# A change to a kernel

A Trainium2 kernel in raw Bass. Each change is traced through the code before it is run; then its result is given, and at the end why.

## The kernel

This version passes the check below. Parts that the changes do not touch are left out, as marked.

~~~python
import numpy as np
import concourse.bass as bass
from concourse import mybir
from contextlib import ExitStack
def build_block(nc, x, wq, wk, wv, wproj, q_w, k_w, sub_w, ffn_w, ffn_ws, ffn_xs, out):
    f32, f32r, bf16 = mybir.dt.float32, mybir.dt.float32r, mybir.dt.bfloat16
    i32, u8 = mybir.dt.int32, mybir.dt.uint8
    ALU, ACT, AX = mybir.AluOpType, mybir.ActivationFunctionType, mybir.AxisListType
    P = 128
    T, C = x.shape[0], x.shape[1]
    D = q_w.shape[0]
    H = wq.shape[1] // D
    NT = T // P
    KT = C // P
    NPAIR = NT // 2
    EPS = 1e-5
    SCALE = float(D) ** -0.5
    BIG = 1e30
    E4M3_MAX = 448.0
    ORDER = [3, 4, 2, 5, 1, 6, 0, 7]
    GROUPS = [sorted(ORDER[:4], reverse=True), sorted(ORDER[4:], reverse=True)]
    RANK = {i: (g, GROUPS[g].index(i)) for g in range(2) for i in GROUPS[g]}
    CHUNKS = [[(j, min(j + 4, i + 1)) for j in range(0, i + 1, 4)] for i in ORDER]
    CHUNK0 = [sum(len(c) for c in CHUNKS[:s]) for s in range(NT + 1)]
    CPH = CHUNK0[NT]
    WIDE = 4
    NEEDS = [max(ORDER[:s + 1]) // 2 + 1 for s in range(NT)]
    def past(eng, sem, count):
        if not isinstance(count, int) or count > 0:
            eng.wait_ge(sem, count)
    ctx = ExitStack()
    with ctx:
        def sb(name, shape, dt=f32):
            return ctx.enter_context(nc.sbuf_tensor(name, shape, dt))
        def pb(name, shape, dt=f32):
            return ctx.enter_context(nc.psum_tensor(name, shape, dt))
        def sem(name):
            return ctx.enter_context(nc.semaphore(name))
        ident = sb("ident", [P, P])
        ident_b = sb("ident_b", [P, P], bf16)
        minus_half = sb("minus_half", [P, NT])
        slopes = sb("slopes", [P, H])
        dist = sb("dist", [P, T])
        acc = sb("acc", [P, NT, C])
        xT_hi = sb("xT_hi", [P, KT, T], f32r)
        xT_lo = sb("xT_lo", [P, KT, T], f32r)
        w_raw = sb("w_raw", [P, 2, KT, 3 * D])
        w_hi = sb("w_hi", [P, 2, KT, 3 * D], f32r)
        w_lo = sb("w_lo", [P, 2, KT, 3 * D], f32r)
        wp_raw = sb("wp_raw", [P, 2, C])
        wp_hi = sb("wp_hi", [P, 2, C], f32r)
        wp_lo = sb("wp_lo", [P, 2, C], f32r)
        stage = sb("stage", [P, 2, 2, 3 * D])
        squares = sb("squares", [P, 2, 2 * D])
        qk_ms = sb("qk_ms", [P, 2, 4])
        qk_r = sb("qk_r", [P, 2, 4])
        qk_n = sb("qk_n", [P, 2, 2, 2, D])
        turned = sb("turned", [P, 2, 4 * P])
        qk_raw = sb("qk_raw", [P, 2, 4 * P])
        passed = [nc.dram_tensor(f"passed{b}", (P, 4 * P), f32, kind="Internal").ap() for b in range(2)]
        qT_hi = sb("qT_hi", [P, 2, T], f32r)
        qT_lo = sb("qT_lo", [P, 2, T], f32r)
        kT_hi = sb("kT_hi", [P, 2, T], f32r)
        kT_lo = sb("kT_lo", [P, 2, T], f32r)
        v_hi = sb("v_hi", [P, 2, NT, D], f32r)
        v_lo = sb("v_lo", [P, 2, NT, D], f32r)
        bias = sb("bias", [P, 2, T])
        probs = sb("probs", [P, 2, T])
        neg_max = sb("neg_max", [P, 2, NT])
        row_sum = sb("row_sum", [P, 2, 2, 4])
        pT_hi = [sb(f"pT_hi{g}", [P, WIDE, 4 * P], f32r) for g in range(2)]
        pT_lo = [sb(f"pT_lo{g}", [P, WIDE, 4 * P], f32r) for g in range(2)]
        pT_hi_far = [sb(f"pT_hi_far{g}", [P, GROUPS[g][0] + 1 - WIDE, 2 * P], f32r) for g in range(2)]
        pT_lo_far = [sb(f"pT_lo_far{g}", [P, GROUPS[g][0] + 1 - WIDE, 2 * P], f32r) for g in range(2)]
        yT_hi = sb("yT_hi", [P, 2, 4 * P], f32r)
        yT_lo = sb("yT_lo", [P, 2, 4 * P], f32r)
        y_raw = sb("y_raw", [P, 2, 4 * P])
        y_sq = sb("y_sq", [P, 4 * P])
        y_ms = sb("y_ms", [P, 2, 4])
        y_el2 = sb("y_el2", [P, 2, 4])
        y_r = sb("y_r", [P, 2, 4])
        q_col = sb("q_col", [P, 4])
        stats = sb("stats", [P, NT, 6])
        mean_var = sb("mean_var", [P, NT, 2])
        rstd = sb("rstd", [P, NT])
        xs_b = sb("xs_b", [P, 1], bf16)
        ffn_s = sb("ffn_s", [P, 4])
        w8 = sb("w8", [P, KT, C], mybir.dt.from_np(np.dtype("uint8")))
        wb = sb("wb", [P, KT, C], bf16)
        w8T = sb("w8T", [P, KT, C], bf16)
        xqT = sb("xqT", [P, KT, P], bf16)
        x_u = sb("x_u", [P, KT * P])
        x_m = sb("x_m", [P, KT * P])
        score_big = pb("score_big", [P, 1024])
        score_small = pb("score_small", [P, 512])
        pT_ps = [pb(f"pT_ps{b}", [P, 512]) for b in range(2)]
        yT_ps = pb("yT_ps", [P, 512])
        qkv_ps = pb("qkv_ps", [P, 512])
        misc = pb("misc", [P, 512])
        x_loaded = [sem(f"x_loaded{n}") for n in range(4)]
        small_loaded = sem("small_loaded")
        w8_loaded = sem("w8_loaded")
        w_loaded = [sem(f"w_loaded{b}") for b in range(2)]
        wp_loaded = [sem(f"wp_loaded{b}") for b in range(2)]
        w_split = sem("w_split")
        wp_split = sem("wp_split")
        const_ready = sem("const_ready")
        pool_step = sem("pool_step")
        dve_step = sem("dve_step")
        xn_ready = sem("xn_ready")
        xT_ready = sem("xT_ready")
        xT_hi_done = sem("xT_hi_done")
        xT_read = sem("xT_read")
        var_ready = sem("var_ready")
        rstd_ready = sem("rstd_ready")
        wb_ready = sem("wb_ready")
        w8T_ready = sem("w8T_ready")
        w8T_read = sem("w8T_read")
        ffn_scaled = sem("ffn_scaled")
        x_stepped = sem("x_stepped")
        x_clipped = sem("x_clipped")
        x_masked = sem("x_masked")
        x_step_ready = sem("x_step_ready")
        xq_ready = sem("xq_ready")
        ffn_ready = sem("ffn_ready")
        ffn_added = sem("ffn_added")
        qkv_ready = sem("qkv_ready")
        qkv_read = sem("qkv_read")
        qk_squared = sem("qk_squared")
        qk_meansq = sem("qk_meansq")
        qk_normed = sem("qk_normed")
        qk_summed = sem("qk_summed")
        qk_r_ready = sem("qk_r_ready")
        w_hi_done = sem("w_hi_done")
        wp_scaled = sem("wp_scaled")
        wp_hi_done = sem("wp_hi_done")
        wq_col_ready = sem("wq_col_ready")
        qkT_ready = sem("qkT_ready")
        qkT_hi_done = sem("qkT_hi_done")
        v_hi_done = sem("v_hi_done")
        v_split = sem("v_split")
        bias_ready = sem("bias_ready")
        scores_ready = sem("scores_ready")
        scores_masked = sem("scores_masked")
        probs_ready = sem("probs_ready")
        pT_ready = sem("pT_ready")
        pT_hi_done = sem("pT_hi_done")
        pT_split = sem("pT_split")
        yT_ready = sem("yT_ready")
        y_hi_done = sem("y_hi_done")
        y_squared = sem("y_squared")
        y_split = sem("y_split")
        y_copied = sem("y_copied")
        y_turned = sem("y_turned")
        y_summed = sem("y_summed")
        y_meaned = sem("y_meaned")
        el2_ready = sem("el2_ready")
        y_normed = sem("y_normed")
        proj_ready = sem("proj_ready")
        proj_added = sem("proj_added")
        blocks_turned = sem("blocks_turned")
        qk_put = sem("qk_put")
        qk_moved = sem("qk_moved")
        qk_split = sem("qk_split")
        stored = sem("stored")
        block = ctx.enter_context(nc.Block())
        wq_v = wq.rearrange("(k p) (h d) -> p k h d", p=P, d=D)
        wk_v = wk.rearrange("(k p) (h d) -> p k h d", p=P, d=D)
        wv_v = wv.rearrange("(k p) (h d) -> p k h d", p=P, d=D)
        wp_v = wproj.rearrange("(h p) c -> p h c", p=P)
        x_v = x.rearrange("(t p) c -> p t c", p=P)
        out_v = out.rearrange("(t p) c -> p t c", p=P)
        def over_heads(eng, body):
            body(0, 0, None, 0)
            body(1, 1, 0, 1)
            with eng.Fori(1, H // 2 - 1) as pair:
                body(pair * 2, 0, pair, None)
                body(pair * 2 + 1, 1, None, pair + 1)
            body(H - 2, 0, NT - 1, None)
            body(H - 1, 1, None, None)
        def scale_qk(eng, h, k):
            eng.tensor_tensor(
                qk_n[:, k % 2], stage_of(h, k)[:, :, 0:2 * D].rearrange("p t (a d) -> p t a d", d=D),
                qk_r[:, k % 2, :].rearrange("p (t a) -> p t a", a=2).unsqueeze(3).broadcast_to([P, 2, 2, D]),
                ALU.mult).then_inc(qk_normed, 1)
        w8T_ps = misc[:, :].bitcast(bf16)
        WARM_UP = 24
        KEEP_WARM = 10
        def qkv_bank(h, k):
            return yT_ps if isinstance(h, int) and k % 2 and (h == 0 or h == 1 and k <= 5) else qkv_ps
        def xT_bank(n):
            return (pT_ps[0][:, :], pT_ps[1][:, :], misc[:, :], score_small[:, :])[n]
        def first_ps(k):
            return (score_big[:, 0:4 * P], score_big[:, 4 * P:8 * P], misc[:, :], pT_ps[1][:, :])[k]
        def stage_of(h, k):
            if isinstance(h, int) and h == 0 and k >= 2:
                room = (turned if k == 2 else qk_raw)[:, :, :].rearrange("p b n -> p (b n)")
                return room[:, 0:6 * D].rearrange("p (t n) -> p t n", t=2)
            return stage[:, k % 2]
        def squares_of(h, k):
            if isinstance(h, int) and h == 0 and k % 2:
                return y_raw[:, 0, :].rearrange("p (t n) -> p t n", t=2)
            return squares[:, :, :]
        def bias_xn(t):
            return bias[:, t // 4, (t % 4) * C:(t % 4 + 1) * C]
        def is_last(h):
            return isinstance(h, int) and h == H - 1
        def is_first(h):
            return isinstance(h, int) and h == 0
        def has_head(h):
            return not (isinstance(h, int) and h >= H)
        def ss_ps(h, g):
            if is_last(h):
                return qkv_ps[:, :] if g == 0 else score_big[:, 4 * P:8 * P]
            return misc[:, :] if g == 0 else yT_ps[:, :]
        def proj_ps(h, g, half):
            if is_last(h):
                return (score_small[:, :], score_big[:, 0:4 * P], qkv_ps[:, :], misc[:, :])[2 * g + half]
            return (misc[:, :], yT_ps[:, :], qkv_ps[:, :], misc[:, :])[2 * g + half]
        def pT_at(near, far, g, a, b):
            return near[g][:, a:b, :] if b <= WIDE else far[g][:, a - WIDE:b - WIDE, :]
        def by_block(ap):
            return ap.rearrange("p (t a c) -> p t a c", t=2, a=4)
        def moved(k, which):
            return qk_raw[:, k % 2, :].rearrange("p (a t w c) -> p t w a c", a=4, t=2, w=2)[:, :, which]
        def score_at(i):
            w = (i + 1) * P
            if i < 4:
                return score_small, 0, [(0, w)]
            if w == 640:
                return score_big, 128, [(0, 384), (384, 640)]
            return score_big, 0, [(0, 512), (512, w)]
        @block.sync
        def _(sp):
            for n in range(4):
                quarter = slice(n * NT // 4, (n + 1) * NT // 4)
                sp.dma_start(acc[:, quarter, :], x_v[:, quarter, :]).then_inc(x_loaded[n], 16)
            def load_w(h, par):
                for n, w in enumerate((wq_v, wk_v, wv_v)):
                    sp.dma_start(w_raw[:, par, :, n * D:(n + 1) * D], w[:, :, h, :]).then_inc(w_loaded[par], 16)
            def load_wp(h, par):
                sp.dma_start(wp_raw[:, par, :], wp_v[:, h, :]).then_inc(wp_loaded[par], 16)
            def move_qk(h, k):
                m = NPAIR * (h - 1) + k
                sp.wait_ge(blocks_turned, m + 1)
                sp.nop(nofuse=True)
                past(sp, qk_moved, 64 * (m - 1))
                sp.nop(nofuse=True)
                sp.dma_start(passed[k % 2], turned[:, k % 2, :]).then_inc(qk_put, 16)
                sp.wait_ge(qk_put, 16 * (m + 1))
                sp.nop(nofuse=True)
                sp.wait_ge(qk_split, m + NPAIR - 1)
                sp.nop(nofuse=True)
                if isinstance(h, int) and h == 1 and k < 2:
                    sp.wait_ge(v_split, NPAIR)
                    sp.wait_ge(qk_normed, NPAIR)
                for b in range(4):
                    sp.dma_start(qk_raw[32 * b:32 * b + 32, k % 2, :].rearrange("i (a r) -> i a r", a=4),
                                 passed[k % 2].rearrange("(a i) (b r) -> b i a r", a=4, b=4)[b]).then_inc(qk_moved, 16)
            load_w(0, 0)
            load_w(1, 1)
            load_wp(0, 0)
            def head(h, par, tile, after):
                if has_head(h + 2):
                    sp.wait_ge(w_split, h + 1)
                    load_w(h + 2, par)
                if not is_last(h):
                    past(sp, wp_split, h)
                    load_wp(h + 1, 1 - par)
                    for k in range(NPAIR):
                        move_qk(h + 1, k)
            over_heads(sp, head)
            for g in range(2):
                for n, i in enumerate(GROUPS[g]):
                    if n % 2 == 0:
                        sp.wait_ge(proj_added, 4 * (H - 1) + 2 * g + n // 2 + 1)
                    sp.dma_start(out_v[:, i, :], acc[:, i, :]).then_inc(stored, 16)
            sp.wait_ge(stored, 16 * NT)
        @block.gpsimd
        def _(pool):
            steps = [0]
            def link(ins):
                steps[0] += 1
                ins.then_inc(pool_step, 1)
                pool.wait_ge(pool_step, steps[0])
            def then_x(ins, t, step):
                ins.then_inc(x_stepped, 1)
                pool.wait_ge(x_stepped, t * 3 + step)
                pool.nop(nofuse=True)
            pool.memset(minus_half[:, :], -0.5)
            link(pool.memset(ident[:, :], 0.0))
            pool.affine_select(out=ident[:, :], in_=ident[:, :], compare_op=ALU.not_equal, fill=1.0, base=0,
                               pattern=[[-1, P]], channel_multiplier=1).then_inc(const_ready, 1)
            pool.wait_ge(const_ready, 1)
            pool.tensor_copy(ident_b[:, :], ident[:, :]).then_inc(const_ready, 1)
            for h in range(H):
                pool.memset(slopes[:, h:h + 1], float(np.float32(2.0 ** (-0.5 * (h + 1)))))
            link(pool.iota(dist[:, :], pattern=[[-1, T]], base=T - P, channel_multiplier=1,
                           allow_small_or_imprecise_dtypes=True))
            pool.affine_select(out=dist[:, :], in_=dist[:, :], compare_op=ALU.is_ge, fill=BIG, base=T - P,
                               pattern=[[-1, T]], channel_multiplier=1).then_inc(const_ready, 1)
            for n in range(2):
                at = slice(n * NT // 2, (n + 1) * NT // 2)
                pool.wait_ge(var_ready, n + 1)
                pool.tensor_tensor(rstd[:, at], rstd[:, at], minus_half[:, at], ALU.pow).then_inc(rstd_ready, 1)
            def split_w(h, par):
                pool.wait_ge(w_loaded[par], 48 * (h // 2 + 1) if isinstance(h, int) else (h - par) * 24 + 48)
                past(pool, qkv_ready, (h - 1) * NT)
                pool.nop(nofuse=True)
                pool.tensor_copy(w_hi[:, par], w_raw[:, par]).then_inc(w_hi_done, 1)
                pool.wait_ge(w_hi_done, h + 1)
                pool.tensor_tensor(w_lo[:, par], w_raw[:, par], w_hi[:, par].bitcast(f32),
                                   ALU.subtract).then_inc(w_split, 1)
            def split_wp(h, par):
                pool.wait_ge(wp_loaded[par], 16 * (h // 2 + 1) if isinstance(h, int) else (h - par) * 8 + 16)
                past(pool, proj_ready, (h - 1) * 4)
                pool.nop(nofuse=True)
                pool.tensor_scalar(wp_raw[:, par], wp_raw[:, par], q_col[:, 3:4], None,
                                   ALU.mult).then_inc(wp_scaled, 1)
                pool.wait_ge(wp_scaled, h + 1)
                pool.nop(nofuse=True)
                pool.tensor_copy(wp_hi[:, par], wp_raw[:, par]).then_inc(wp_hi_done, 1)
                pool.wait_ge(wp_hi_done, h + 1)
                pool.tensor_tensor(wp_lo[:, par], wp_raw[:, par], wp_hi[:, par].bitcast(f32),
                                   ALU.subtract).then_inc(wp_split, 1)
            def norm_qk(h, k):
                n = NPAIR * h + k
                pool.wait_ge(qk_meansq, n + 1)
                pool.tensor_tensor(qk_r[:, k % 2, :], qk_ms[:, k % 2, :], minus_half[:, 0:4],
# ... lines 330 to 333 left out
                if isinstance(h, int) and h == 1 and k < 2:
                    pool.wait_ge(qkT_ready, NPAIR - 1 + k)
                else:
                    pool.wait_ge(blocks_turned, n - NPAIR - 1)
                scale_qk(pool, h, k)
            def split_v(h, par, k):
                n = NPAIR * h + k
                pool.wait_ge(qkv_read, 2 * n + 2)
                past(pool, yT_ready, 2 * (h - 1))
                pool.nop(nofuse=True)
                v = stage_of(h, k)[:, :, 2 * D:3 * D]
                pool.tensor_copy(v_hi[:, par, 2 * k:2 * k + 2, :], v).then_inc(v_hi_done, 1)
                pool.wait_ge(v_hi_done, n + 1)
                pool.nop(nofuse=True)
                pool.tensor_tensor(v_lo[:, par, 2 * k:2 * k + 2, :], v, v_hi[:, par, 2 * k:2 * k + 2, :].bitcast(f32),
                                   ALU.subtract).then_inc(v_split, 1)
            def clip_x(t):
                tokens = slice(t * P, (t + 1) * P) if isinstance(t, int) else bass.ds(t * P, P)
                flat = x_u[:, :].rearrange("p (k t) -> p k t", t=P)
                then_x(pool.tensor_tensor(flat, xT_hi[:, :, tokens].bitcast(f32), xT_lo[:, :, tokens].bitcast(f32), ALU.add), t, 1)
                then_x(pool.tensor_scalar(x_u[:, :], x_u[:, :], ffn_s[:, 1:2], 1.0, ALU.mult, ALU.mult), t, 2)
                pool.tensor_scalar(x_u[:, :], x_u[:, :], E4M3_MAX, -E4M3_MAX, ALU.min, ALU.max).then_inc(x_clipped, 1)
            def round_x(t):
                pool.wait_ge(x_step_ready, t + 1)
                past(pool, ffn_ready, t)
                pool.nop(nofuse=True)
                then_x(pool.tensor_tensor(x_u[:, :], x_u[:, :], x_m[:, :], ALU.add), t, 3)
                pool.tensor_tensor(xqT[:, :, :].rearrange("p k t -> p (k t)"), x_u[:, :], x_m[:, :],
                                   ALU.subtract).then_inc(xq_ready, 1)
            def norm_y(h, g):
                pool.wait_ge(y_meaned, 2 * h + g + 1)
                pool.tensor_tensor(y_r[:, g, :], y_ms[:, g, :], minus_half[:, 0:4], ALU.pow).then_inc(y_normed, 1)
# ... lines 366 to 371 left out
            norm_qk(0, 3)
            for k in range(NPAIR):
                split_v(0, 0, k)
            pool.wait_ge(small_loaded, 80)
# ... lines 376 to 407 left out
        def _(pe):
            def product(dst, a_hi, a_lo, b_hi, b_lo, start=True, stop=True):
                pe.matmul(dst, a_hi, b_hi, start=start, stop=False)
                pe.matmul(dst, a_hi, b_lo, start=False, stop=False)
                return pe.matmul(dst, a_lo, b_hi, start=False, stop=stop)
            def project(h, par, k):
                if k == 0:
                    pe.wait_ge(w_split, h + 1)
                past(pe, qkv_read, NT * h + k - (1 if isinstance(h, int) and (h == 0 or h == 1 and k <= 6) else 0))
                if k == 0 and not (isinstance(h, int) and h <= 2):
                    pe.wait_ge(proj_added, 4 * (h - 3) + 3)
                for kt in range(KT):
                    at = (slice(None), kt, slice(k * P, (k + 1) * P))
                    last = product(qkv_bank(h, k)[:, 0:3 * D], xT_hi[at], xT_lo[at], w_hi[:, par, kt], w_lo[:, par, kt],
                                   start=kt == 0, stop=kt == KT - 1)
                last.then_inc(qkv_ready, 1)
            def transpose_first(k):
                pe.wait_ge(qk_normed, k + 1)
                for a in range(2):
                    for t in range(2):
                        last = pe.transpose(first_ps(k)[:, (2 * a + t) * P:(2 * a + t + 1) * P],
                                            qk_n[:, k % 2, t, a, :], ident[:, :])
                last.then_inc(qkT_ready, 1)
            def score(h, par, s):
                i, n = ORDER[s], NT * h + s
                if s == 0 or NEEDS[s] > NEEDS[s - 1]:
                    pe.wait_ge(qk_split, NPAIR * h + NEEDS[s])
                past(pe, scores_masked, n - 1)
                ps, at, parts = score_at(i)
                q = (slice(None), par, slice(i * P, (i + 1) * P))
                for a, b in parts:
                    last = product(ps[:, at + a:at + b], qT_hi[q], qT_lo[q], kT_hi[:, par, a:b], kT_lo[:, par, a:b])
                last.then_inc(scores_ready, 1)
            def transpose_probs(h, s):
                pe.wait_ge(probs_ready, NT * h + s + 1)
                for k, (a, b) in enumerate(CHUNKS[s]):
                    c = CPH * h + CHUNK0[s] + k
                    ps = pT_ps[(CHUNK0[s] + k) % 2]
                    past(pe, pT_split, c - 1)
                    if is_first(h) and s == 1 and k == 0:
                        pe.wait_ge(qk_split, NPAIR)
                    for j in range(a, b):
                        last = pe.transpose(ps[:, (j - a) * P:(j - a + 1) * P],
                                            probs[:, s % 2, j * P:(j + 1) * P], ident[:, :])
                    last.then_inc(pT_ready, 1)
            def attend(h, par, g, half):
# ... lines 454 to 456 left out
                if half == 0:
                    pe.wait_ge(pT_split, CPH * h + CHUNK0[4 * (g + 1)])
                    pe.wait_ge(v_split, NPAIR * h + GROUPS[g][0] // 2 + 1)
                    past(pe, y_split, 2 * h + g)
                    if g == 0:
                        past(pe, y_squared, 2 * h)
                    if g == 0 and is_first(h):
                        pe.wait_ge(qkv_read, NT + 6)
# ... lines 465 to 510 left out
            def transpose_x(n):
                half, kt = n // KT, n % KT
                pe.wait_ge(xn_ready, 4 * half + 4)
                for t in range(4):
                    last = pe.transpose(xT_bank(n)[:, t * P:(t + 1) * P],
                                        bias_xn(4 * half + t)[:, kt * P:(kt + 1) * P], ident[:, :])
                last.then_inc(xT_ready, 1)
            def warm(count):
                for _ in range(count):
                    pe.matmul(score_big[:, 0:4 * P], ident_b[:, :], ident_b[:, :].unsqueeze(1).broadcast_to([P, 4, P]),
                              start=True, stop=True)
            def transpose_w8():
                pe.wait_ge(wb_ready, 1)
                pe.wait_ge(qk_split, NPAIR)
                for o in range(KT):
                    for i in range(KT):
                        last = pe.transpose(w8T_ps[:, (i * KT + o) * P:(i * KT + o + 1) * P],
                                            wb[:, o, i * P:(i + 1) * P], ident_b[:, :])
                last.then_inc(w8T_ready, 1)
            def ffn(h, t):
                pe.wait_ge(xq_ready, t + 1)
                pe.wait_ge(y_split, 2 * h)
                for kt in range(KT):
                    last = pe.matmul(yT_ps[:, 0:C], xqT[:, kt, :], w8T[:, kt, :], start=kt == 0, stop=kt == KT - 1)
                last.then_inc(ffn_ready, 1)
# ... lines 536 to 572 left out
                        if not last:
                            project(h + 1, 1 - par, 2)
                        if not first:
                            attend(h - 1, 1 - par, 1, 1)
                    if s == 2:
                        if not first:
                            project_out(h - 1, 1 - par, 0, 0)
                        if not last:
                            project(h + 1, 1 - par, 4)
                    if s == 3:
                        if tile is not None:
                            ffn(h, tile)
                        if not last:
                            project(h + 1, 1 - par, 5)
                        if tile is not None:
                            pe.wait_ge(ffn_added, tile + 1)
                        if not first:
                            project_out(h - 1, 1 - par, 0, 1)
                    if s == 4:
                        if not last:
                            project(h + 1, 1 - par, 6)
                        if not first:
                            turn_y(h - 1, 1)
                    if s == 5:
                        attend(h, par, 0, 0)
                        if not last:
                            project(h + 1, 1 - par, 7)
                    if s == 6:
                        attend(h, par, 0, 1)
                        if not first:
                            project_out(h - 1, 1 - par, 1, 0)
                    if s == 7 and not first:
                        project_out(h - 1, 1 - par, 1, 1)
                    transpose_probs(h, s)
                    if s == 7 and first:
                        transpose_w8()
                    if s == 7 and has_head(h + 2):
                        project(h + 2, par, 0)
            over_heads(pe, head)
            turn_y(H - 1, 0)
            project_out(H - 1, 1, 0, 0)
            project_out(H - 1, 1, 0, 1)
            attend(H - 1, 1, 1, 0)
            attend(H - 1, 1, 1, 1)
            turn_y(H - 1, 1)
            project_out(H - 1, 1, 1, 0)
            project_out(H - 1, 1, 1, 1)
        @block.scalar
        def _(act):
            def copy_qkv(h, k):
                n, pair = NT * h + k, NPAIR * h + k // 2
                act.wait_ge(qkv_ready, n + 1)
                if k % 2 == 0 and not is_first(h):
                    last = k // 2 + 1 if isinstance(h, int) and h == 1 and k <= 2 else pair - 1
                    act.wait_ge(v_split, last)
                    act.wait_ge(qk_normed, last)
                act.activation(stage_of(h, k // 2)[:, k % 2, :], qkv_bank(h, k)[:, 0:3 * D], ACT.Copy).then_inc(qkv_read, 1)
            def square_qk(h, k):
                n = NPAIR * h + k
                act.wait_ge(qkv_read, 2 * n + 2)
                past(act, qk_meansq, n - (1 if is_first(h) else 0))
                act.activation(squares_of(h, k), stage_of(h, k)[:, :, 0:2 * D], ACT.Square).then_inc(qk_squared, 1)
            def first_hi(k):
                act.wait_ge(qkT_ready, k + 1)
                at = slice(2 * k * P, (2 * k + 2) * P)
                act.activation(qT_hi[:, 0, at], first_ps(k)[:, 0:2 * P], ACT.Copy, scale=q_col[:, 2:3])
                act.activation(kT_hi[:, 0, at], first_ps(k)[:, 2 * P:4 * P], ACT.Copy).then_inc(qkT_hi_done, 1)
            def qk_hi(h, par, k):
                act.wait_ge(qk_moved, 64 * (NPAIR * (h - 1) + k + 1))
                at = slice(2 * k * P, (2 * k + 2) * P)
                act.activation(by_block(qT_hi[:, par, at]), moved(k, 0), ACT.Copy, scale=q_col[:, 2:3])
                act.activation(by_block(kT_hi[:, par, at]), moved(k, 1), ACT.Copy).then_inc(qkT_hi_done, 1)
            def exps(h, par, s):
                i, n = ORDER[s], NT * h + s
                g, r = RANK[i]
                act.wait_ge(scores_masked, n + 1)
                act.activation(probs[:, s % 2, 0:(i + 1) * P], probs[:, s % 2, 0:(i + 1) * P], ACT.Exp,
                               bias=neg_max[:, par, s:s + 1], scale=-1.0,
                               accum_out=row_sum[:, par, g, r:r + 1]).then_inc(probs_ready, 1)
            def probs_hi(h, s):
                g, r = RANK[ORDER[s]]
                for k, (a, b) in enumerate(CHUNKS[s]):
                    act.wait_ge(pT_ready, CPH * h + CHUNK0[s] + k + 1)
                    act.activation(pT_at(pT_hi, pT_hi_far, g, a, b)[:, :, r * P:(r + 1) * P],
                                   pT_ps[(CHUNK0[s] + k) % 2][:, 0:(b - a) * P].rearrange("p (j t) -> p j t", t=P),
                                   ACT.Copy).then_inc(pT_hi_done, 1)
            def y_out(h, g):
                act.wait_ge(yT_ready, 2 * h + g + 1)
                act.activation(y_raw[:, g, :], yT_ps[:, :], ACT.Copy).then_inc(y_copied, 1)
                act.activation(yT_hi[:, g, :], yT_ps[:, :], ACT.Copy).then_inc(y_hi_done, 1)
            def square_y(h, g):
                act.wait_ge(y_turned, 2 * h + g + 1)
                past(act, y_summed, 2 * h + g)
                act.activation(y_sq[:, :], ss_ps(h, g), ACT.Square).then_inc(y_squared, 1)
            def make_bias(h, par):
                past(act, scores_masked, NT * (h - 1))
                act.activation(bias[:, par, :], dist[:, :], ACT.Copy, scale=slopes[:, bass.ds(h, 1)]
                               ).then_inc(bias_ready, 1)
            act.dma_start(q_col[:, 0:1], q_w).then_inc(small_loaded, 16)
            act.dma_start(q_col[:, 1:2], k_w).then_inc(small_loaded, 16)
            act.dma_start(q_col[:, 3:4], sub_w).then_inc(small_loaded, 16)
            act.dma_start(xs_b[:, :], ffn_xs.broadcast_to([P, 1])).then_inc(small_loaded, 16)
            act.dma_start(ffn_s[:, 2:3], ffn_ws.broadcast_to([P, 1])).then_inc(small_loaded, 16)
            act.dma_start(w8[:, :, :], ffn_w.rearrange("(k p) i -> p k i", p=P)).then_inc(w8_loaded, 16)
            act.wait_ge(w_loaded[0], 48)
            act.activation(w_hi[:, 0], w_raw[:, 0], ACT.Copy).then_inc(w_hi_done, 1)
            def round_xT(n):
                half, kt = n // KT, n % KT
                act.wait_ge(xT_ready, n + 1)
                act.activation(xT_hi[:, kt, half * 512:(half + 1) * 512], xT_bank(n),
                               ACT.Copy).then_inc(xT_hi_done, 1)
            round_xT(0)
            round_xT(1)
            act.wait_ge(const_ready, 3)
            copy_qkv(0, 0)
            copy_qkv(0, 1)
            square_qk(0, 0)
            round_xT(2)
            round_xT(3)
            copy_qkv(0, 2)
            copy_qkv(0, 3)
            square_qk(0, 1)
            copy_qkv(0, 4)
            copy_qkv(0, 5)
            square_qk(0, 2)
            copy_qkv(0, 6)
            act.wait_ge(wq_col_ready, 1)
            first_hi(0)
            copy_qkv(0, 7)
            square_qk(0, 3)
            first_hi(1)
            make_bias(0, 0)
            copy_qkv(1, 0)
            first_hi(2)
            copy_qkv(1, 1)
            exps(0, 0, 0)
            first_hi(3)
# ... lines 710 to 739 left out
                            copy_qkv(h + 1, 3)
                            square_qk(h + 1, 1)
                    if s == 3:
                        if not last:
                            copy_qkv(h + 1, 4)
                        exps(h, par, 3)
                        probs_hi(h, 2)
                        if not last:
                            copy_qkv(h + 1, 5)
                            square_qk(h + 1, 2)
                    if s == 4:
                        probs_hi(h, 3)
                        exps(h, par, 4)
                        if not last:
                            qk_hi(h + 1, 1 - par, 0)
                            copy_qkv(h + 1, 6)
                    if s == 5:
                        if not first:
                            square_y(h - 1, 1)
                        exps(h, par, 5)
                        probs_hi(h, 4)
                        if not last:
                            qk_hi(h + 1, 1 - par, 1)
                            copy_qkv(h + 1, 7)
                            square_qk(h + 1, 3)
                    if s == 6:
                        probs_hi(h, 5)
                        exps(h, par, 6)
                        if not last:
                            make_bias(h + 1, 1 - par)
                    if s == 7:
                        probs_hi(h, 6)
                        exps(h, par, 7)
                        if first:
                            act.wait_ge(wb_ready, 1)
                        y_out(h, 0)
                        if not last:
                            qk_hi(h + 1, 1 - par, 2)
                        if first:
                            act.wait_ge(w8T_ready, 1)
                            act.activation(w8T[:, :, :].rearrange("p k o -> p (k o)"), w8T_ps[:, 0:KT * C],
                                           ACT.Copy).then_inc(w8T_read, 1)
            over_heads(act, head)
            probs_hi(H - 1, NT - 1)
            square_y(H - 1, 0)
            y_out(H - 1, 1)
            square_y(H - 1, 1)
        @block.vector
        def _(dve):
            steps = [0]
            def link(ins):
                steps[0] += 1
                ins.then_inc(dve_step, 1)
                dve.wait_ge(dve_step, steps[0])
            def mean_squares(h, k):
                n = NPAIR * h + k
                dve.wait_ge(qk_squared, n + 1)
                past(dve, qk_normed, n - 1)
                dve.tensor_reduce(qk_ms[:, k % 2, :], squares_of(h, k).rearrange("p t (a d) -> p (t a) d", d=D),
                                  AX.X, ALU.add).then_inc(qk_summed, 1)
                dve.wait_ge(qk_summed, n + 1)
                dve.tensor_scalar(qk_ms[:, k % 2, :], qk_ms[:, k % 2, :], 1.0 / D, EPS,
                                  ALU.mult, ALU.add).then_inc(qk_meansq, 1)
            def turn_blocks(h, k):
                m = NPAIR * (h - 1) + k
                dve.wait_ge(qk_normed, m + NPAIR + 1)
                if isinstance(h, int) and h == 1 and k < 2:
                    dve.wait_ge(v_split, NPAIR - 1)
                past(dve, qk_put, 16 * (m - 1))
                dve.nop(nofuse=True)
                dve.transpose(turned[:, k % 2, :].rearrange("p (b n c) -> p b n c", b=4, n=4),
                              qk_n[:, k % 2].rearrange("p t a (b c) -> p b (t a) c", b=4)).then_inc(blocks_turned, 1)
            def first_lo(k):
                dve.wait_ge(qkT_hi_done, k + 1)
                at = slice(2 * k * P, (2 * k + 2) * P)
                dve.scalar_tensor_tensor(qT_lo[:, 0, at], first_ps(k)[:, 0:2 * P], q_col[:, 2:3],
                                         qT_hi[:, 0, at].bitcast(f32), ALU.mult, ALU.subtract)
                dve.tensor_tensor(kT_lo[:, 0, at], first_ps(k)[:, 2 * P:4 * P], kT_hi[:, 0, at].bitcast(f32),
                                  ALU.subtract).then_inc(qk_split, 1)
            def qk_lo(h, par, k):
                dve.wait_ge(qkT_hi_done, NPAIR * h + k + 1)
                at = slice(2 * k * P, (2 * k + 2) * P)
                for t in range(2):
                    dve.scalar_tensor_tensor(by_block(qT_lo[:, par, at])[:, t], moved(k, 0)[:, t], q_col[:, 2:3],
                                             by_block(qT_hi[:, par, at].bitcast(f32))[:, t], ALU.mult, ALU.subtract)
                dve.tensor_tensor(by_block(kT_lo[:, par, at]), moved(k, 1), by_block(kT_hi[:, par, at].bitcast(f32)),
                                  ALU.subtract).then_inc(qk_split, 1)
            def mask(h, par, s):
                i, n = ORDER[s], NT * h + s
                ps, at, _ = score_at(i)
                w = (i + 1) * P
                dve.wait_ge(scores_ready, n + 1)
                if s == 0:
                    dve.wait_ge(bias_ready, h + 1)
                s2, h2 = (s - 2, h) if s >= 2 else (s - 2 + NT, h - 1)
                past(dve, pT_ready, CPH * h2 + CHUNK0[s2 + 1])
                dve.nop(nofuse=True)
                dve.tensor_tensor_reduce(out=probs[:, s % 2, 0:w], in0=ps[:, at:at + w],
                                         in1=bias[:, par, (NT - 1 - i) * P:(NT - 1 - i) * P + w],
                                         scale=1.0, scalar=3.0e38, op0=ALU.add, op1=ALU.min,
                                         accum_out=neg_max[:, par, s:s + 1]).then_inc(scores_masked, 1)
            def probs_lo(h, s):
                g, r = RANK[ORDER[s]]
                for k, (a, b) in enumerate(CHUNKS[s]):
                    dve.wait_ge(pT_hi_done, CPH * h + CHUNK0[s] + k + 1)
                    dve.tensor_tensor(pT_at(pT_lo, pT_lo_far, g, a, b)[:, :, r * P:(r + 1) * P],
                                      pT_ps[(CHUNK0[s] + k) % 2][:, 0:(b - a) * P].rearrange("p (j t) -> p j t", t=P),
                                      pT_at(pT_hi, pT_hi_far, g, a, b)[:, :, r * P:(r + 1) * P].bitcast(f32),
                                      ALU.subtract).then_inc(pT_split, 1)
            def y_lo(h, g):
                dve.wait_ge(y_hi_done, 2 * h + g + 1)
                dve.tensor_tensor(yT_lo[:, g, :], yT_ps[:, :], yT_hi[:, g, :].bitcast(f32),
                                  ALU.subtract).then_inc(y_split, 1)
            def y_mean(h, par, g):
                dve.scalar_tensor_tensor(y_el2[:, g, :], row_sum[:, par, g, :], EPS, row_sum[:, par, g, :],
                                         ALU.mult, ALU.mult).then_inc(el2_ready, 1)
                dve.wait_ge(y_squared, 2 * h + g + 1)
                dve.tensor_reduce(y_ms[:, g, :], y_sq[:, :].rearrange("p (r d) -> p r d", d=D),
                                  AX.X, ALU.add).then_inc(y_summed, 1)
                dve.wait_ge(el2_ready, 2 * h + g + 1)
                dve.wait_ge(y_summed, 2 * h + g + 1)
                dve.scalar_tensor_tensor(y_ms[:, g, :], y_ms[:, g, :], 1.0 / D, y_el2[:, g, :],
                                         ALU.mult, ALU.add).then_inc(y_meaned, 1)
            def add_out(h, g, half):
                dve.wait_ge(proj_ready, 4 * h + 2 * g + half + 1)
                dve.wait_ge(y_normed, 2 * h + g + 1)
                for r in (2 * half, 2 * half + 1):
                    t = GROUPS[g][r]
                    last = dve.scalar_tensor_tensor(acc[:, t, :], proj_ps(h, g, half)[:, (r % 2) * C:(r % 2 + 1) * C],
                                                    y_r[:, g, r:r + 1], acc[:, t, :], ALU.mult, ALU.add)
                last.then_inc(proj_added, 1)
            def tiles_of(half):
                return range(half * NT // 2, (half + 1) * NT // 2)
            def moments(half):
                for t in tiles_of(half):
                    if t % 2 == 0:
                        dve.wait_ge(x_loaded[t // 2], 16)
                    last = dve.bn_stats(stats[:, t, :], acc[:, t, :])
                link(last)
            def variances(half):
                for t in tiles_of(half):
                    last = dve.bn_aggr(mean_var[:, t, :], stats[:, t, :])
                link(last)
                at = slice(tiles_of(half)[0], tiles_of(half)[-1] + 1)
                dve.tensor_scalar(rstd[:, at], mean_var[:, at, 1], EPS, None, ALU.add).then_inc(var_ready, 1)
            def normed(half):
                dve.wait_ge(rstd_ready, half + 1)
                for t in tiles_of(half):
                    dve.tensor_scalar(bias_xn(t), acc[:, t, :], mean_var[:, t, 0:1], rstd[:, t:t + 1],
                                      ALU.subtract, ALU.mult).then_inc(xn_ready, 1)
            def split_xT(n):
                half, kt = n // KT, n % KT
                at = slice(half * 512, (half + 1) * 512)
                dve.wait_ge(xT_hi_done, n + 1)
                dve.tensor_tensor(xT_lo[:, kt, at], xT_bank(n), xT_hi[:, kt, at].bitcast(f32),
                                  ALU.subtract).then_inc(xT_read, 1)
            def step_of_x(t):
                dve.wait_ge(x_clipped, t + 1)
                dve.tensor_scalar(x_m[:, :].bitcast(i32), x_u[:, :].bitcast(i32), 0x7F800000, None,
                                  ALU.bitwise_and).then_inc(x_masked, 1)
                dve.wait_ge(x_masked, t + 1)
                dve.tensor_scalar(x_m[:, :], x_m[:, :], 2.0 ** -6, 1.5 * 2.0 ** 20, ALU.max,
                                  ALU.mult).then_inc(x_step_ready, 1)
            code, sign, mag = y_raw[:, 0, :].bitcast(i32), y_raw[:, 0, :], y_raw[:, 1, :]
            wide = wb[:, :, :].rearrange("p k i -> p (k i)")
            def decode_w8(s):
                if s == 0:
                    dve.wait_ge(w8_loaded, 16)
                    dve.wait_ge(qk_meansq, NPAIR)
                    link(dve.tensor_copy(code, w8[:, :, :].rearrange("p k i -> p (k i)")))
                if s == 1:
# ... lines 911 to 922 left out
            def norm_first(k):
                dve.wait_ge(qk_r_ready, k + 1)
                past(dve, qkT_ready, k - 1)
                scale_qk(dve, 0, k)
            moments(0)
# ... lines 928 to 954 left out
            def add_ffn(t):
                dve.wait_ge(ffn_ready, t + 1)
                rows = acc[:, t, :] if isinstance(t, int) else acc[:, bass.ds(t, 1), :].rearrange("p t c -> p (t c)")
                dve.scalar_tensor_tensor(rows, yT_ps[:, 0:C], ffn_s[:, 3:4], rows, ALU.mult, ALU.add
                                         ).then_inc(ffn_added, 1)
            def head(h, par, tile, after):
                first, last = is_first(h), is_last(h)
                for s in range(NT):
# ... lines 963 to 988 left out
                    if s == 3:
# ... lines 990 to 993 left out
                        if tile is not None:
                            dve.wait_ge(ffn_added, tile + 1)
                            dve.nop(nofuse=True)
                        if not first:
                            add_out(h - 1, 0, 0)
# ... lines 999 to 1049 left out
def kernel(L0_attn_x, L0_attn_Wq, L0_attn_Wk, L0_attn_Wv, L0_attn_Wproj, L0_attn_q_rms_w, L0_attn_k_rms_w,
# ... lines 1051 to 1065 left out
    for name, a in shaped.items():
        a = np.ascontiguousarray(a)
        arrays["in_" + name] = a
        aps[name] = nc.dram_tensor("in_" + name, a.shape, mybir.dt.from_np(a.dtype), kind="ExternalInput").ap()
    rows, cols = shaped["x"].shape
    out = nc.dram_tensor("out", (rows, cols), mybir.dt.float32, kind="ExternalOutput").ap()
# ... lines 1072 to 1075 left out
~~~

## The check

Each version is built for the chip and then run in the instruction-level simulator with its race detector on. The run must end, and the outputs must be finite and agree with the reference within bounds. A version can fail by a data race, a semaphore race, a deadlock, NaN or inf, wrong values, a read of memory that it has not written, or a refusal by the build. The simulator fills memory that was never written with NaN and refuses most reads of bytes that still belong to an earlier tile. The race detector takes semaphore waits and drains, with what follows from them, as order. Queue order serves between TensorE's matmuls and transposes, except in the row-tile case below; on another engine it does not order a compute instruction's write after an earlier compute instruction's read, whatever the distance. It also counts as data races, when nothing orders them, two engines on one PSUM bank and 32-partition quadrant, reads included; two matmuls from different row tiles of one tiling mode into one bank and quadrant; and two Pool instructions in which different Q7 cores both read or both write the same 16 partitions, the cores being counted from each operand's start partition. A wait on an engine's compute instruction covers its earlier compute instructions. Most reads of SBUF or PSUM bytes last written under another tensor's name are refused, padding included.

## Change 1, to the kernel above

~~~diff
--- before.py
+++ after.py
@@ -57,7 +57,6 @@
         qk_n = sb("qk_n", [P, 2, 2, 2, D])
         turned = sb("turned", [P, 2, 4 * P])
         qk_raw = sb("qk_raw", [P, 2, 4 * P])
-        passed = [nc.dram_tensor(f"passed{b}", (P, 4 * P), f32, kind="Internal").ap() for b in range(2)]
         qT_hi = sb("qT_hi", [P, 2, T], f32r)
         qT_lo = sb("qT_lo", [P, 2, T], f32r)
         kT_hi = sb("kT_hi", [P, 2, T], f32r)
@@ -159,7 +158,6 @@
         proj_ready = sem("proj_ready")
         proj_added = sem("proj_added")
         blocks_turned = sem("blocks_turned")
-        qk_put = sem("qk_put")
         qk_moved = sem("qk_moved")
         qk_split = sem("qk_split")
         stored = sem("stored")
@@ -244,19 +242,15 @@
                 m = NPAIR * (h - 1) + k
                 sp.wait_ge(blocks_turned, m + 1)
                 sp.nop(nofuse=True)
-                past(sp, qk_moved, 64 * (m - 1))
-                sp.nop(nofuse=True)
-                sp.dma_start(passed[k % 2], turned[:, k % 2, :]).then_inc(qk_put, 16)
-                sp.wait_ge(qk_put, 16 * (m + 1))
-                sp.nop(nofuse=True)
                 sp.wait_ge(qk_split, m + NPAIR - 1)
                 sp.nop(nofuse=True)
                 if isinstance(h, int) and h == 1 and k < 2:
                     sp.wait_ge(v_split, NPAIR)
                     sp.wait_ge(qk_normed, NPAIR)
-                for b in range(4):
-                    sp.dma_start(qk_raw[32 * b:32 * b + 32, k % 2, :].rearrange("i (a r) -> i a r", a=4),
-                                 passed[k % 2].rearrange("(a i) (b r) -> b i a r", a=4, b=4)[b]).then_inc(qk_moved, 16)
+                for a in range(4):
+                    for b in range(4):
+                        sp.dma_start(qk_raw[32 * b:32 * b + 32, k % 2, a * P:(a + 1) * P],
+                                     turned[32 * a:32 * a + 32, k % 2, b * P:(b + 1) * P]).then_inc(qk_moved, 16)
             load_w(0, 0)
             load_w(1, 1)
             load_wp(0, 0)
@@ -638,7 +632,7 @@
                 act.activation(qT_hi[:, 0, at], first_ps(k)[:, 0:2 * P], ACT.Copy, scale=q_col[:, 2:3])
                 act.activation(kT_hi[:, 0, at], first_ps(k)[:, 2 * P:4 * P], ACT.Copy).then_inc(qkT_hi_done, 1)
             def qk_hi(h, par, k):
-                act.wait_ge(qk_moved, 64 * (NPAIR * (h - 1) + k + 1))
+                act.wait_ge(qk_moved, 256 * (NPAIR * (h - 1) + k + 1))
                 at = slice(2 * k * P, (2 * k + 2) * P)
                 act.activation(by_block(qT_hi[:, par, at]), moved(k, 0), ACT.Copy, scale=q_col[:, 2:3])
                 act.activation(by_block(kT_hi[:, par, at]), moved(k, 1), ACT.Copy).then_inc(qkT_hi_done, 1)
@@ -805,7 +799,7 @@
                 dve.wait_ge(qk_normed, m + NPAIR + 1)
                 if isinstance(h, int) and h == 1 and k < 2:
                     dve.wait_ge(v_split, NPAIR - 1)
-                past(dve, qk_put, 16 * (m - 1))
+                past(dve, qk_moved, 256 * (m - 1))
                 dve.nop(nofuse=True)
                 dve.transpose(turned[:, k % 2, :].rearrange("p (b n c) -> p b n c", b=4, n=4),
                               qk_n[:, k % 2].rearrange("p t a (b c) -> p b (t a) c", b=4)).then_inc(blocks_turned, 1)
~~~

### Trace

1. The diff, hunk by hunk.
- Hunk 1 removes the DRAM tensors `passed0` and `passed1`.
- Hunk 2 removes the semaphore `qk_put`.
- Hunk 3, `move_qk` on the sync queue: it removes `past(sp, qk_moved, 64 * (m - 1))`, the store into `passed`, `sp.wait_ge(qk_put, 16 * (m + 1))` and two nops. Four DRAM-to-SBUF DMAs become sixteen SBUF-to-SBUF DMAs from `turned` to `qk_raw`, each adding 16 to `qk_moved`.
- Hunk 4, `qk_hi` on ScalarE: the wait on `qk_moved` goes from 64 to 256 per move.
- Hunk 5, `turn_blocks` on VectorE: the wait on `qk_put` becomes `past(dve, qk_moved, 256 * (m - 1))`.

2. Sizes. `ORDER` has eight tiles, so NT = 8, NPAIR = 4 and m = 4(h − 1) + k. `over_heads` calls `move_qk(h + 1, k)` for k = 0..3 for every head except the last, so m runs 0..4(H − 1) − 1. H comes from the inputs and is not printed.

3. Data mapping. The old load read `passed` as "(a i) (b r) -> b i a r": `qk_raw[32b + i, a*128 + r] = turned[32a + i, b*128 + r]`. The new DMA for (a, b) writes `qk_raw[32b:32b+32, k%2, a*128:(a+1)*128]` from `turned[32a:32a+32, k%2, b*128:(b+1)*128]`. That is the same element map. The sixteen destinations are disjoint and cover 128 × 512. Both sides are f32, [32, 128], with partitions in dim 0 and a contiguous last dim, so a plain copy from SP is legal and needs no cast. The values are unchanged when the order holds.

4. Read of `turned` after its write. `sp.wait_ge(blocks_turned, m + 1)` stays ahead of all sixteen DMAs, and the transpose of move m carries `.then_inc(blocks_turned, 1)`. The whole slot is written under the name `turned` before it is read.

5. Write of `qk_raw[:, k % 2]` after the readers of move m − 2. Head 0's `first_lo` gives `qk_split` four increments, and `qk_lo` of move j brings it to j + 5. The wait `qk_split >= m + 3` is therefore `qk_lo` of move m − 2, which itself waited for `qkT_hi_done` of that move. The waits on `v_split` and `qk_normed` for h == 1, k < 2 protect head 0's staging in `qk_raw`; they are kept.

6. Counts on `qk_moved`. Each move now adds 16 × 16 = 256. `qk_hi` of move m waits for 256(m + 1); `turn_blocks` of move m waits for 256(m − 1). Both constants match the number of DMAs. Whether a semaphore value four times larger is a limit, the Trainium skill does not say.

7. What made a count on `qk_moved` mean "move m has landed" in the passing code? The load of move m followed `sp.wait_ge(qk_put, 16 * (m + 1))`, so `qk_put` had one DMA in flight at a time. For `qk_moved`, the printed wait `64 * (m - 1)` covers only move m − 2, and `qk_split >= m + 3` also covers only m − 2. By those two waits alone, move m − 1's loads could still be in flight when move m's were issued. The passing version still passes, so some other chain must order move m behind the completion of move m − 1, or behind ScalarE's wait for it.

8. Search for that chain. In the ScalarE `head`, `qk_hi(h+1, .., 0)` is at s == 4, k = 1 at s == 5, k = 2 at s == 7. `square_qk(h + 1, 1)` comes before s == 3, and `square_qk(h + 1, 2)` at s == 3. So `turn_blocks` for k = 1 does not depend through `qk_normed` on `qk_hi` for k = 0. The placement of `turn_blocks` and `qk_lo` in the VectorE `head` is left out, so a chain through VectorE order cannot be confirmed. One way to settle step 7 is SP queue behaviour: the old `qk_put` wait followed a 128-partition DMA on all 16 engines. The Trainium skill, "DMA: Bandwidth & Descriptors", states that a DMA's semaphore increment is a strongly ordered write that lands only after every earlier write from that engine. On the chip, `qk_put >= 16(m+1)` thus also covered move m − 1's loads before move m's loads were issued. That wait is removed in hunk 3.

9. New code, first trips. Move 0: SP waits `blocks_turned >= 1`, `qk_split >= 3`, `v_split >= 4`, `qk_normed >= 4`, and issues 16 DMAs. Move 1: it waits `blocks_turned >= 2` and `qk_split >= 4`, the last of head 0's `first_lo`. No line waits on `qk_moved`. `turn_blocks(1, 1)` has `past(dve, qk_moved, 0)`, which emits nothing. On the printed lines, moves 0 and 1, 32 DMAs, can be in flight together on one semaphore.

10. The waiters at 256. `qk_hi(1, 1, 0)` waits `qk_moved >= 256`, and `turn_blocks` for m = 2 waits for the same value. Issue order is not completion order: the same page says completion is not FIFO per issuing engine, and that two transfers in flight on one semaphore let the later one's increments fill the count. A total of 256 can be made of, say, fifteen DMAs of move 0 and one of move 1. That is a wait that different increments can meet.

11. Middle and last trips. At m = 6, `turn_blocks` waits for 1280 = moves 0..4. Move 5 was released by `blocks_turned >= 6` and `qk_split >= 8`, which covers move 3 only, so move 5 can again overlap move 4 at that wait. The last move repeats the pattern. This VectorE wait is new on `qk_moved`; the old one on `qk_put` was unambiguous because SP waited out each store. If 256(m − 1) is met early, the transpose overwrites `turned[:, k % 2]` while move m − 2 still reads it, which is a data race that follows from the ambiguous wait.

12. Deadlock? `turn_blocks` m needs move m − 2, which needs `blocks_turned >= m − 1` and `qk_split >= m + 1`, that is `qk_lo` of move m − 4, plus for m = 2, 3 `v_split >= 4`, `qk_normed >= 4` and `qk_split >= 3` or 4. These are new conditions for VectorE, since the old `qk_put` store came before the `qk_split` wait. `turn_blocks(1, 2)` already waits for `qk_normed >= 7`, late in the schedule; the exact VectorE order is left out, and no cycle shows in the printed lines.

13. Weighing. The mapping, shapes and totals hold. The printed lines leave moves m − 1 and m unordered on `qk_moved`, while two engines wait at the boundary between them; the SP wait that separated them is gone. First should come the ambiguous wait at 256, with the data race on `turned` or `qk_raw` as its consequence. The uncertainty is step 7: an unseen VectorE order may already separate consecutive moves, in which case the version would pass. The forecast is a semaphore race on `qk_moved`.

Verdict before the run: it fails with a semaphore race (chance of passing: 42 in 100).

### Result

The version failed with a semaphore race.

~~~text
SemaphoreRace: Activation (I-3062) waits for semaphore $167 qk_moved >= 256, which can be met by SP (I-74) (incremented it to 16), SP (I-75) (incremented it to 32), SP (I-76) (incremented it to 48), SP (I-77) (incremented it to 64), SP (I-78) (incremented it to 80), SP (I-79) (incremented it to 96), SP (I-80) (incremented it to 112), SP (I-81) (incremented it to 128), SP (I-82) (incremented it to 144), SP (I-83) (incremented it to 160), SP (I-84) (incremented it to 176), SP (I-85) (incremented it to 192), SP (I-86) (incremented it to 208), SP (I-87) (incremented it to 224), SP (I-88) (incremented it to 240), SP (I-89) (incremented it to 256) and also by SP (I-77) (incremented it to 64), SP (I-78) (incremented it to 80), SP (I-79) (incremented it to 96), SP (I-80) (incremented it to 112), SP (I-81) (incremented it to 128), SP (I-82) (incremented it to 144), SP (I-83) (incremented it to 16
~~~

## Trying a fix

Step 10 found it. Activation (I-3062) is `qk_hi` of move 0, waiting for `qk_moved` >= 256; SP (I-74) to (I-89) are its sixteen DMAs. The cut second list starts at I-77. SP has to see `256 * m` before issuing move m, which also covers `turn_blocks`.

~~~diff
--- before.py
+++ after.py
@@ -242,4 +242,6 @@
                 m = NPAIR * (h - 1) + k
                 sp.wait_ge(blocks_turned, m + 1)
+                sp.nop(nofuse=True)
+                past(sp, qk_moved, 256 * m)
                 sp.nop(nofuse=True)
                 sp.wait_ge(qk_split, m + NPAIR - 1)
~~~

Move m now adds to `qk_moved` only after moves 0 to m - 1 are complete, so every increment beyond a count of 256(m + 1) or 256(m - 1) follows those that the wait counted. The SP wait needs only DMAs already issued, so it adds no cycle. What remains is the left-out VectorE order, where `turn_blocks` now waits for loads that need `qk_split`, and the larger semaphore total. Both look harmless. Chance of passing: 86 in 100.

The patched version passed the check.

The run confirms the order added on SP; the patched version was not run on a chip. It cures the fault: increments beyond each awaited total now follow the increments that make up that total, for the waits on ScalarE and on VectorE. "SP has to see" is too strong, as a semaphore for each buffer would also do. The patch gives up overlap between consecutive moves and keeps the direct copies. The added nop was not tested alone.

## Why change 1 failed

The rule comes from the Trainium skill, "DMA: Bandwidth & Descriptors": one semaphore per buffer in flight, because a later DMA's increments fill the count. It reports stale reads on trn2, so a run on the chip could read stale data too (not run). The passing kernel had `sp.wait_ge(qk_put, 16 * (m + 1))` between the loads of consecutive moves; that wait likely protected them.

The trace in hindsight. The forecast was right. Steps 9 and 10 decided it. Step 12 is false in "`qk_split >= m + 1`, that is `qk_lo` of move m − 4, plus ... `qk_split >= 3` or 4": for m = 2 and 3, m + 1 is itself 3 or 4, counts from `first_lo`, not an added condition. Its "These are new conditions for VectorE" is also too wide: `blocks_turned >= m − 1` already stood before the old store, and for m = 3 move 0's waits on `v_split` and `qk_normed` came before the store of move 1 in SP order. The result settles the doubt of steps 8 and 13: no left-out VectorE order separates the two moves. Step 8's account of the old protection rests on an inference, not run. No deadlock appeared in the patched version.

To carry over. When a change removes a wait between batches of DMAs that share one semaphore, check that each batch's increments are ordered after the waits for the previous batch's total, or after the increments that those waits count. A wait for that total before the next batch is issued is one way. If batches in alternating buffers are meant to overlap, check that each buffer has its own semaphore and count.
